# A change to a kernel

A Trainium2 kernel in raw Bass. Each change is traced through the code before it is run; then its result is given, and at the end why.

## The inputs

From the reference program:

~~~python
kernel_name = 'mk_flamingo_gated_d2_seqx_r8_6ca507'
~~~

The reference program's inputs, by name, type and shape:

~~~text
x: float32 [16, 128, 256]
ctx_2048: float32 [16, 128, 256]
mask_BxSx4224_bf0: bool [16, 128, 528]
g_xattn: float32 [2]
g_ffn: float32 [2]
L0_xattn_encoding: float32 [2, 1, 1, 256, 8]
L0_xattn_Wq: float32 [128, 128]
L0_xattn_bq: float32 [128]
L0_xattn_Wk: float32 [128, 128]
L0_xattn_bk: float32 [128]
L0_xattn_Wv: float32 [128, 128]
L0_xattn_bv: float32 [128]
L0_xattn_Wm: float32 [128, 128]
L0_xattn_bm: float32 [128]
L0_ffn_w1: float32 [1024, 256]
L0_ffn_w2: float32 [256, 1024]
L1_xattn_wq: float32 [256, 256]
L1_xattn_wk: float32 [256, 256]
L1_xattn_wv: float32 [256, 256]
L1_xattn_wo: float32 [256, 256]
L1_ffn_gate_w: float32 [8, 256]
L1_ffn_w_gate: float32 [8, 256, 176]
L1_ffn_w_up: float32 [8, 256, 176]
L1_ffn_w_down: float32 [8, 176, 256]
L1_ffn_sw_gate: float32 [256, 704]
L1_ffn_sw_up: float32 [256, 704]
L1_ffn_sw_down: float32 [704, 256]
L1_ffn_shared_gate_w: float32 [256, 1]
~~~

## The kernel

This version passes the check below. Parts that the changes do not touch are left out, as marked.

~~~python
from contextlib import ExitStack
import numpy as np
import concourse.bass as bass
from concourse import mybir
F32 = mybir.dt.float32
BF16 = mybir.dt.bfloat16
F16 = mybir.dt.float16
ALU = mybir.AluOpType
ACT = mybir.ActivationFunctionType
AX = mybir.AxisListType
P = 128
B = 16
D = 256
H, HD = 16, 8
INNER = 1024
E, I, IS = 8, 176, 704
HID = E * I + IS
NCH = -(-HID // P)
NCO = E + 1
GROUP = 4
NG = B // GROUP
EPS = 1e-5
# ... lines 23 to 26 left out
class At:
    def __init__(self, half, odd, rep=None):
        self.half, self.odd = half, odd
        self.rep = 2 * half + odd if rep is None else rep
    def plus(self, k):
        n = self.odd + k
        return At(self.half + n // 2, n % 2, self.rep + k)
    @property
    def b(self):
        return self.half * 2 + self.odd
    def count(self, per, more):
# ... lines 38 to 49 stand in the diff
    ctx = ExitStack()
    with ctx:
        def sb(name, shape, dt=F32):
            return ctx.enter_context(nc.sbuf_tensor(name, shape, dt))
        def sem(name):
            return ctx.enter_context(nc.semaphore(name))
# ... lines 56 to 69 left out
        first = Arena("first_arena", 15360)
        qst = first([2, H, D], BF16)
        kst = first([2, H, D], BF16)
        pT = first([8, 2 * D])
        vst = first([2, 2, H, 32])
# ... lines 75 to 80 stand in the diff
        w1 = second([2, INNER])
        w2 = second([8, D])
        second.at = 0
        wgu_hi = second([2, 2 * HID], F16)
        wgu_lo = second([2, 2 * HID], F16)
        third = Arena("third_arena", 9856)
# ... lines 87 to 92 left out
        third.at = 0
        kTc = third([2, 2, D])
        vc = third([2, 2, D])
        xc = third([2, D])
        xcT = third([2, 2, P])
        qTc = third([2, 2, P])
        pc = third([2, D])
        pcT = third([2, P])
# ... lines 101 to 108 stand in the diff
        self_ = third([NCH * P], rows=3 * NCO)
        sel = third([NCH * P], BF16, rows=3 * NCO)
        cT = third([B * P], BF16, rows=3 * NCO)
# ... lines 112 to 119 left out
        on = fourth([D])
        fourth.at = 0
        xT_hi = fourth([2, B * P], F16)
        xT_lo = fourth([2, B * P], F16)
        xd = fourth([2, D])
        xdT = fourth([2, 2, P])
        x_all = sb("x_all", [P, B, D])
        stat = sb("stat", [P, B, 2])
        bnst = sb("bnst", [P, 2, 6])
        agg = sb("agg", [P, 2])
        rstd = sb("rstd", [P, B])
        half_pow = sb("half_pow", [P, 2 * B])
        ident = sb("ident", [P, P])
        identb = sb("identb", [P, P], BF16)
        gates = sb("gates", [P, 4])
        tg = sb("tg", [P, 4])
        pair = [ctx.enter_context(nc.psum_tensor(f"pair{n}", [P, 1024], F32)) for n in range(3)]
        last2 = [ctx.enter_context(nc.psum_tensor(f"bank{n}", [P, 512], F32)) for n in range(6, 8)]
        bank = [pair[n // 2][:, (n % 2) * 512:(n % 2) * 512 + 512] for n in range(6)]
# ... lines 139 to 147 left out
        onesf = sb("onesf", [P, P])
# ... lines 149 to 157 left out
        den = sb("den", [P, B])
        nrm = sb("nrm", [P, 2])
# ... lines 160 to 167 stand in the diff
        cf = sb("cf", [P, B, NCO])
        cfr = sb("cfr", [P, B, NCO])
        cfp = sb("cfp", [P, B, 3, NCO], BF16)
# ... lines 171 to 176 stand in the diff
        s_xiT = sem("x_rounded_turned")
        s_xiTs = sem("x_rounded_turned_stored")
# ... lines 179 to 209 left out
        s_yC = sem("attention_output_done")
        s_xC = sem("x_updated_c")
# ... lines 212 to 218 stand in the diff
        s_xdTs = sem("xdT_stored")
        s_xr = sem("x_scaled")
        s_vb = sem("vector_step_b")
        s_ur = sem("vector_step_routing")
# ... lines 223 to 230 stand in the diff
        s_rta = sem("routing_exp_done")
        s_cT = sem("coefficients_turned")
        s_cTs = sem("coefficients_turned_stored")
        s_g = sem("gate_done")
# ... lines 235 to 241 stand in the diff
        s_x = [sem(f"x_loaded_{g}") for g in range(4)]
# ... lines 243 to 245 left out
        s_pool0 = sem("prepared_by_gpsimd")
# ... lines 247 to 278 left out
        s_apart = {e: sem(f"apart_{n}") for n, e in enumerate(
# ... lines 280 to 284 left out
        s_out = sem("stored")
# ... lines 286 to 292 stand in the diff
        o_scr = nc.dram_tensor("o_scratch", (4, 32, 4 * D), F32).ap()
        psS = pair
        psST = [bank[4], bank[5]]
        psPV = bank[6]
        psM = bank[7]
        psMb = bank[7].bitcast(BF16)
        psXT, psH = bank[7].bitcast(BF16), [pair[0][:, :], pair[1][:, :]]
# ... lines 300 to 307 stand in the diff
            def __call__(self, ins):
# ... lines 309 to 311 left out
            def wait(self):
                self.eng.wait_ge(self.s, self.base + self.n)
        def apart(eng):
            eng.sem_inc(s_apart[eng.engine], 1)
        @block.sync
        def _(sp):
# ... lines 318 to 323 left out
            sp.dma_start(ident[:, :], a["ident"]).then_inc(s_cst, 16)
# ... lines 325 to 374 left out
            def step(at):
                last, nxt, two, three = at.plus(-1), at.plus(1), at.plus(2), at.plus(3)
# ... lines 377 to 394 left out
            load_ctx(At(0, 0))
            sp.wait_ge(s_prep, 1)
            sp.wait_ge(s_pool0, 6)
            step(At(-1, 0))
            step(At(-1, 1))
# ... lines 400 to 411 stand in the diff
                    sp.wait_ge(s_oC, at.count(1, -1))
                sp.dma_start(kTc[:, at.odd, :, 0:P],
                             a["ctxT"][bass.ds(at.b, 1)].rearrange("b (c p) s -> p (b c) s", p=P))\
                  .then_inc(s_kv[at.odd], 16)
                sp.dma_start(vc[:, at.odd, 0, :], a["ctx"][bass.ds(at.b, 1)]
# ... lines 417 to 423 stand in the diff
        @block.gpsimd
        def _(pool):
            ch = Chain(pool, s_pool0)
            ch(nc.gpsimd.memset(half_pow[:, 0:B], -0.5))
            ch(nc.gpsimd.memset(half_pow[:, B:2 * B], 0.5))
            nc.gpsimd.memset(onesf[:, :], 1.0)
# ... lines 430 to 436 left out
            def split(at, w, used, ready, written):
                pool.wait_ge(used, at.count(1, 1))
                if at.rep >= 2:
                    pool.wait_ge(written[at.odd], at.half * 32)
                base = at.count(8, 4 * w)
                def done(ins, k):
# ... lines 443 to 471 left out
            nc.gpsimd.tensor_tensor(rstd[:, :], rstd[:, :], half_pow[:, 0:B], ALU.pow)\
              .then_inc(s_pool0, 1)
            pool.wait_ge(s_b0, PB_NORM)
            nc.gpsimd.tensor_tensor(tb[:, 3, :], tb[:, 3, :], half_pow[:, B:2 * B], ALU.pow)\
              .then_inc(s_pool0, 1)
            def norm_b(at):
# ... lines 478 to 480 left out
                nc.gpsimd.tensor_tensor(nrm[:, at.odd:at.odd + 1], ssq[:, at.odd:at.odd + 1],
                                        half_pow[:, B:B + 1], ALU.pow).then_inc(s_nr, 1)
            steps(pool, norm_b, 0, B, 2, 2)
# ... lines 484 to 492 stand in the diff
            nc.scalar.activation(tg[:, :], gates[:, :], ACT.Tanh).then_inc(s_act0, 1)
            def exp(at, h):
# ... lines 495 to 497 left out
                nc.scalar.activation(pT[:, h % 8, :], psST[h % 2][:, :], ACT.Exp,
                                     scale=float(HD) ** -0.5).then_inc(s_exp, 1)
            def store_o(at, pair):
# ... lines 501 to 503 left out
                nc.scalar.activation(o_sb[:, 2 * pair:2 * pair + 2, :],
                                     psPV[:, :].rearrange("p (g n) -> p g n", g=2),
                                     ACT.Copy).then_inc(s_oe, 1)
            def store_max(at, hf):
                act.wait_ge(s_mt, at.count(2, hf + 1))
                if at.rep >= 1:
                    last = at.plus(-1)
                    act.wait_ge(s_mx[last.odd][hf], last.half * 16 + 16)
                nc.scalar.activation(nmT[:, hf, :], psMb[0:16, 0:D], ACT.Copy).then_inc(s_me, 1)
# ... lines 513 to 523 left out
            def step(at):
                nxt, last = at.plus(1), at.plus(-1)
# ... lines 526 to 557 left out
            def gelu(at):
# ... lines 559 to 561 left out
                nc.scalar.activation(h1[:, :], psH[at.odd], ACT.Gelu,
                                     scale=tb[:, 6, bass.ds(at.b, 1)]).then_inc(s_g1, 1)
# ... lines 564 to 574 left out
            def store_hT(at):
# ... lines 576 to 578 left out
                nc.scalar.activation(hT[:, at.odd, :, :], psHT.rearrange("p (c s) -> p c s", c=8),
                                     ACT.Copy, bias=-ROUND).then_inc(s_hTs, 1)
            def act_b(at):
                last, nxt, two = at.plus(-1), at.plus(1), at.plus(2)
# ... lines 583 to 586 left out
                if last.real():
                    store_hT(last)
# ... lines 589 to 591 left out
            act_b(At(-1, 0))
# ... lines 593 to 600 stand in the diff
                        act.wait_ge(s_oC, nxt.count(1, -1))
                    nc.scalar.activation(vc[:, nxt.odd, 1, :], psV[:, 0:D], ACT.Copy)\
                      .then_inc(s_vCs, 1)
                if at.real():
# ... lines 605 to 607 left out
                    nc.scalar.activation(pcT[:, :, :],
                                         psTp[:, 0:D].rearrange("p (c s) -> p c s", c=2),
                                         ACT.Copy).then_inc(s_pTs, 1)
                if two.real():
                    act.wait_ge(s_xcT, two.count(1, 1))
                    if two.rep >= 2:
                        act.wait_ge(s_vC, two.count(1, -1))
                    nc.scalar.activation(xcT[:, two.odd, :, :],
                                         psTx[:, 0:D].rearrange("p (c s) -> p c s", c=2),
                                         ACT.Copy).then_inc(s_xcTs, 1)
                if at.real():
# ... lines 619 to 621 left out
                    nc.scalar.activation(oTc[:, :, :],
                                         psO[:, 0:D].rearrange("p (c s) -> p c s", c=2),
                                         ACT.Copy).then_inc(s_oCs, 1)
                if nxt.real():
                    act.wait_ge(s_mC, nxt.count(1, 1))
                    if nxt.rep >= 2:
                        act.wait_ge(s_pT, nxt.count(1, -1))
# ... lines 629 to 673 stand in the diff
            pe.wait_ge(s_prep, 3)
# ... lines 675 to 683 left out
            def project_k(at):
                pe.wait_ge(s_ctx[at.odd], at.half * 16 + 16)
# ... lines 686 to 744 left out
            def step(at):
                last, nxt, two, three = at.plus(-1), at.plus(1), at.plus(2), at.plus(3)
                old = at.plus(-2)
# ... lines 748 to 808 left out
            def turn_x(at):
                pe.wait_ge(s_xi, at.count(1, 1))
                if at.rep >= 1:
                    pe.wait_ge(s_xiTs, at.count(1, 0))
                for c in range(2):
                    ins = nc.tensor.transpose(psXT[:, c * P:c * P + P],
                                              xi[:, at.odd, c * P:c * P + P], identb[:, :])
                ins.then_inc(s_xiT, 1)
# ... lines 817 to 843 left out
            def step_b(at):
                last, old, two = at.plus(-1), at.plus(-2), at.plus(2)
                if two.real():
                    turn_x(two)
                if old.real():
                    output(old)
                if last.real():
                    turn_h(last)
                if two.real():
                    hidden(two)
            step_b(At(-1, 0))
            step_b(At(-1, 1))
            steps(pe, step_b, 0, B + 2, 4, 4)
            pe.wait_ge(s_xB, B)
# ... lines 858 to 863 stand in the diff
                        pe.wait_ge(s_qkCs, nxt.count(1, 0))
# ... lines 865 to 872 left out
                if last.real():
                    pe.wait_ge(s_oCs, last.count(1, 1))
                    if last.rep >= 1:
                        pe.wait_ge(s_xC, last.count(1, 0))
# ... lines 877 to 895 left out
                if two.real():
                    pe.wait_ge(s_xc, two.count(1, 1))
                    if two.rep >= 1:
                        pe.wait_ge(s_xcTs, two.count(1, 0))
# ... lines 900 to 903 left out
                if nxt.real():
                    pe.wait_ge(s_qkCs, nxt.count(1, 1))
                    pe.wait_ge(s_kv[nxt.odd], nxt.half * 32 + 32)
# ... lines 907 to 912 left out
                if at.real():
# ... lines 914 to 916 left out
                    for e in range(2):
                        for c in range(2):
                            ins = nc.tensor.matmul(psO[:, e * P:e * P + P],
# ... lines 920 to 1000 stand in the diff
            dve.wait_ge(s_dve, 1)
            nc.vector.memset(kst[MAXROW:MAXROW + 2, :, :, :], 1.0).then_inc(s_prep, 1)
            for b in range(B):
                if b % 4 == 0:
                    dve.wait_ge(s_x[b // 4], 16)
                nc.vector.bn_stats(bnst[:, b % 2, :], x_all[:, b, :]).then_inc(s_dve, 1)
                dve.wait_ge(s_dve, 2 + 2 * b)
                nc.vector.bn_aggr(stat[:, b, :], bnst[:, b % 2, :]).then_inc(s_dve, 1)
# ... lines 1009 to 1029 left out
            def rotate(at, w, made, used, ready):
# ... lines 1031 to 1033 left out
                for i in range(2):
                    ins = nc.vector.scalar_tensor_tensor(
# ... lines 1036 to 1061 left out
            def update(at):
                dve.wait_ge(s_wm, at.count(1, 1))
                xb = x_all[:, bass.ds(at.b, 1), :].rearrange("p b d -> p (b d)")
# ... lines 1065 to 1080 left out
            def step(at):
                old, nxt, two, three = at.plus(-2), at.plus(1), at.plus(2), at.plus(3)
# ... lines 1083 to 1161 left out
            def xb(at):
                return x_all[:, bass.ds(at.b, 1), :].rearrange("p b d -> p (b d)")
# ... lines 1164 to 1192 left out
            def step_b(at):
                old, three = at.plus(-2), at.plus(3)
# ... lines 1195 to 1197 left out
                def scale(k, make):
# ... lines 1199 to 1204 left out
                scale(1, lambda: nc.vector.tensor_reduce(col(0), h2[:, at.odd, :], AX.X, ALU.max,
                                                         apply_absolute_value=True))
# ... lines 1207 to 1248 left out
            ts(rstd[:, :], var, EPS, None, ALU.add).then_inc(s_c0, 1)
            dve.wait_ge(s_pool0, 10)
            def normal_c(at):
                if at.rep >= 2:
                    dve.wait_ge(s_xcT, at.count(1, -1))
                ts(xc[:, at.odd, :], xb(at), stat[:, bass.ds(at.b, 1), 0],
# ... lines 1255 to 1260 stand in the diff
                        dve.wait_ge(s_sC, nxt.count(1, -1))
# ... lines 1262 to 1266 left out
                if last.real():
                    dve.wait_ge(s_yC, last.count(1, 1))
                    dve.wait_ge(s_rC, last.count(1, 1))
                    nc.vector.scalar_tensor_tensor(xb(last), psYC[:, 0:D], smc[:, last.odd, 3:4],
                                                   xb(last), ALU.mult, ALU.add).then_inc(s_xC, 1)
# ... lines 1272 to 1277 left out
                if at.real():
                    dve.wait_ge(s_r0, at.count(1, 1))
                    if at.rep >= 2:
                        dve.wait_ge(s_xC, at.count(1, -1))
                    ts(smc[:, at.odd, 3:4], smc[:, at.odd, 2:3], tg[:, 1:2], None, ALU.mult)\
                        .then_inc(s_rC, 1)
                if three.real():
# ... lines 1285 to 1341 stand in the diff
            u(nc.vector.tensor_reduce(den[:, :], l8, AX.X, ALU.max))
            u.wait()
            wide = lambda t: t.unsqueeze(2).to_broadcast([P, B, E])
            tt(rk[:, 0, :, :], l8, wide(den[:, :]), ALU.subtract).then_inc(s_rt, 1)
# ... lines 1346 to 1376 left out
            u(nc.vector.tensor_copy(cfp[:, :, 0, :], cf[:, :, :]))
            u.wait()
            u(tt(cfr[:, :, :], cf[:, :, :], cfp[:, :, 0, :], ALU.subtract))
            u.wait()
# ... lines 1381 to 1404 stand in the diff
    swap = np.array([(d ^ 1) * H + hf * 8 + h for hf in range(2) for d in range(HD) for h in range(8)])
# ... lines 1406 to 1415 left out
    flat = lambda w: w.transpose(1, 0, 2).reshape(D, E * I)
    wgu = np.concatenate([flat(f("L1_ffn_w_gate")), f("L1_ffn_sw_gate"),
                          flat(f("L1_ffn_w_up")), f("L1_ffn_sw_up")], 1)
    wd = np.zeros((NCH * P, D), np.float32)
    wd[:HID] = np.concatenate([f("L1_ffn_w_down").reshape(E * I, D), f("L1_ffn_sw_down")], 0)
    expert = np.minimum(np.arange(NCH * P) // I, E)
    sel = np.tile(np.arange(NCO)[:, None] == expert[None, :], (3, 1)).astype(np.float32)
# ... lines 1423 to 1448 left out
~~~

## The check

Each version is built for the chip and then run in the instruction-level simulator with its race detector on. The run must end, and the outputs must be finite and agree with the reference within bounds. A version can fail by a data race, a semaphore race, a deadlock, NaN or inf, wrong values, a read of memory that it has not written, or a refusal by the build. The simulator fills memory that was never written with NaN and refuses most reads of bytes that still belong to an earlier tile.

## Change 1, to the kernel above

~~~diff
--- before.py
+++ after.py
@@ -38,12 +38,16 @@
         return self.half * (2 * per) + (self.odd * per + more)
     def real(self):
         return 0 <= self.rep < B
-def steps(eng, body, first, last, lead, tail):
+def steps(eng, body, first, last, lead, tail, cut=None, between=None):
     for n in range(first, lead):
         body(At(n // 2, n % 2))
-    with eng.Fori(lead // 2, (B - tail) // 2) as half:
-        body(At(half, 0, lead))
-        body(At(half, 1, lead + 1))
+    marks = [lead] + [cut] * (cut is not None) + [B - tail]
+    for k in range(len(marks) - 1):
+        if k:
+            between()
+        with eng.Fori(marks[k] // 2, marks[k + 1] // 2) as half:
+            body(At(half, 0, marks[k]))
+            body(At(half, 1, marks[k] + 1))
     for n in range(B - tail, last):
         body(At(n // 2, n % 2))
 def build(nc, a, out):
@@ -75,6 +79,10 @@
         o_sb = first([4, D])
         first.at = 0
         wgu = first([2, 2 * HID])
+        first.at = 0
+        wd_hi = first([NCH, D], F16)
+        wd_lo = first([NCH, D], F16)
+        first.at = 2 * 2 * HID
         wd = first([NCH, D])
         wC = first([4, 2, D])
         second = Arena("second_arena", 2 * 2 * HID)
@@ -101,8 +109,9 @@
         oTc = third([2, P])
         third.at = 0
         gs = third([2, 512])
-        hu = third([2, 512])
-        hd = third([3, 512])
+        hu = third([3, 512])
+        hd_hi = third([2, 512], F16)
+        hd_lo = third([2, 512], F16)
         third.at = 0
         cmp_ = third([2, B * E * E])
         third.at = 9 * 512
@@ -160,8 +169,12 @@
         tq = sb("tq", [P, 2, 8])
         smc = sb("smc", [P, 2, 4])
         wr = sb("wr", [P, 2, NCO])
+        wmp = sb("wmp", [P, 2, 8])
         wmax = sb("wmax", [P, 2])
-        wmaxr = sb("wmaxr", [1, P])
+        wmaxr = sb("wmaxr", [1, 2])
+        wsc = sb("wsc", [P, 8])
+        vard = sb("vard", [P, 2])
+        rstdd = sb("rstdd", [P, 2])
         lg = sb("lg", [P, B, NCO])
         rk = sb("rk", [P, 4, B, E])
         tri = sb("tri", [P, 2, E * E])
@@ -171,6 +184,7 @@
         s_wB = sem("ffn_weights_loaded")
         s_wC = sem("attention_weights_loaded")
         s_wD = sem("expert_weights_loaded")
+        s_wS = sem("sel_loaded")
         s_b0 = sem("prepared_b")
         s_b1 = sem("prepared_b_scalar")
         s_xi = sem("x_rounded")
@@ -212,7 +226,6 @@
         s_bnC = sem("bn_stats_done_c")
         s_stC = sem("stats_ready_c")
         s_d0 = sem("prepared_d")
-        s_d1 = sem("prepared_d_scalar")
         s_dP = sem("prepared_d_tensor")
         s_xd = sem("xd_ready")
         s_xdT = sem("xd_turned")
@@ -223,8 +236,17 @@
         s_ws = sem("weights_summed")
         s_c1 = sem("max_found_c")
         s_r0 = sem("sum_inverted_step")
+        s_vd = sem("variance_ready_d")
+        s_rsd = sem("rstd_ready_d")
+        s_wmp = sem("weight_maxima_of_pieces")
+        s_whi = sem("weights_high_parts")
+        s_wlo = sem("weights_low_parts")
+        s_sel = sem("sel_ready")
         s_xhi = sem("xT_hi_stored")
         s_xlo = sem("xT_lo_stored")
+        s_hu = sem("up_taken")
+        s_hh = sem("hidden_high_part")
+        s_hl = sem("hidden_low_part")
         s_lg = sem("logits_done")
         s_lgs = sem("logits_stored")
         s_rt = sem("routing_step")
@@ -235,7 +257,6 @@
         s_u = sem("up_done")
         s_c = sem("coefficients_spread")
         s_si = sem("silu_done")
-        s_t = sem("gate_times_up")
         s_hd = sem("hidden_ready_d")
         s_dn = sem("down_done")
         s_yD = sem("outputs_ready")
@@ -286,7 +307,7 @@
         block = ctx.enter_context(nc.Block())
         CONST_DMAS = 6
         PB_RSTD, PB_NORM, PB_DONE = 1, 2, 3
-        PD_WMAX, PD_DONE = 5, 6
+        PD_COMBINED, PD_ROW, PD_SCALES = 1, 2, 6
         RT_DONE = 2
         q_scr = [nc.dram_tensor(f"q_scratch_{u}", (2, NPART * HD, 8 * D), BF16).ap() for u in range(2)]
         k_scr = [nc.dram_tensor(f"k_scratch_{u}", (2, NPART * HD, 8 * D), BF16).ap() for u in range(2)]
@@ -300,8 +321,21 @@
         psHT = pair[2][:, :]
         psYB = bank[6]
         psTx, psTp, psQK, psV, psO, psSc, psYC = bank[0:7]
-        psTd, psLg = bank[4:6], bank[6:8]
+        psTd = bank[7]
+        psWm = bank[7]
         psG, psU, psC, acc = bank[4:6], bank[6:8], bank[0:2], pair[1][:, :]
+        GU_PIECE, DN_PIECE = 2 * 2 * HID // 8, NCH * D // 8
+        def rows_of(c):
+            return min(P, HID - (c % NCH) * P)
+        def slot(c):
+            return c % NCH % 2
+        def hu_slot(c):
+            return 2 if c % NCH == NCH - 1 else c % NCH % 2
+        def exists(g, c):
+            return c >= 0 or not (isinstance(g, int) and g == 0)
+        def wait_slot(eng, s_used, g, c):
+            if exists(g, c - 2):
+                eng.wait_ge(s_used, g * NCH + max(c - 1, min(c, 0)))
         class Chain:
             def __init__(self, eng, s):
                 self.eng, self.s, self.n, self.base = eng, s, 0, 0
@@ -400,12 +434,12 @@
             steps(sp, step, 0, B + 1, 4, 4)
             sp.wait_ge(s_xA, B)
             sp.dma_start(wC[:, :, :, :], a["wC"]).then_inc(s_wC, 16)
+            sp.dma_start(wr[:, :, :], a["wr"]).then_inc(s_wC, 16)
             sp.dma_start(wgu[:, :, :], a["wgu"]).then_inc(s_wD, 16)
             sp.dma_start(wd[:, :, :], a["wd"]).then_inc(s_wD, 16)
-            sp.dma_start(wr[:, :, :], a["wr"]).then_inc(s_wD, 16)
             sp.dma_start(tri[:, :, :], a["tri"].partition_broadcast(P)).then_inc(s_wD, 16)
             sp.wait_ge(s_xB, B)
-            sp.dma_start(self_, a["sel"]).then_inc(s_wD, 16)
+            sp.dma_start(self_, a["sel"]).then_inc(s_wS, 16)
             def load_keys(at):
                 if at.rep >= 2:
                     sp.wait_ge(s_sC, at.count(1, -1))
@@ -417,7 +451,7 @@
                              .rearrange("b s d -> (b s) d")).then_inc(s_kv[at.odd], 16)
             steps(sp, load_keys, 0, B, 2, 2)
             for g in range(NG):
-                sp.wait_ge(s_yD, g + 2)
+                sp.wait_ge(s_yD, g + 1)
                 sp.dma_start(out[GROUP * g:GROUP * g + GROUP].rearrange("b s d -> s b d"),
                              x_all[:, GROUP * g:GROUP * g + GROUP, :]).then_inc(s_out, 16)
             sp.wait_ge(s_out, 16 * NG)
@@ -484,9 +518,15 @@
             pool.wait_ge(s_c0, 1)
             nc.gpsimd.tensor_tensor(rstd[:, :], rstd[:, :], half_pow[:, 0:B], ALU.pow)\
               .then_inc(s_pool0, 1)
-            pool.wait_ge(s_d0, 1)
-            nc.gpsimd.tensor_tensor(rstd[:, :], rstd[:, :], half_pow[:, 0:B], ALU.pow)\
-              .then_inc(s_pool0, 1)
+            pool.wait_ge(s_wS, 16)
+            nc.gpsimd.tensor_copy(sel, self_).then_inc(s_sel, 1)
+            def rstd_d(at):
+                pool.wait_ge(s_vd, at.count(1, 1))
+                if at.rep >= 2:
+                    pool.wait_ge(s_xd, at.count(1, -1))
+                nc.gpsimd.tensor_tensor(rstdd[:, at.odd:at.odd + 1], vard[:, at.odd:at.odd + 1],
+                                        half_pow[:, 0:1], ALU.pow).then_inc(s_rsd, 1)
+            steps(pool, rstd_d, 0, B, 2, 2)
         @block.scalar
         def _(act):
             act.wait_ge(s_cst, 16 * CONST_DMAS)
@@ -593,8 +633,17 @@
             act_b(At(-1, 1))
             steps(act, act_b, 0, B + 1, 4, 4)
             act.wait_ge(s_xB, B)
+            flat = lambda t: t.rearrange("p a b -> p (a b)")
+            def high_part(n, at, src, dst, size, scale):
+                cols = bass.ds(at.count(size, -n * size), size)
+                nc.scalar.activation(flat(dst)[:, cols], flat(src)[:, cols], ACT.Copy,
+                                     scale=scale).then_inc(s_whi, 1)
             def act_c(at):
-                nxt, two = at.plus(1), at.plus(2)
+                nxt, two, old, older = at.plus(1), at.plus(2), at.plus(-2), at.plus(-3)
+                if older.real():
+                    act.wait_ge(s_lg, older.count(1, 1))
+                    nc.scalar.activation(lg[:, bass.ds(older.b, 1), :].rearrange("p b e -> p (b e)"),
+                                         psTd[:, D:D + NCO], ACT.Copy).then_inc(s_lgs, 1)
                 if nxt.real():
                     act.wait_ge(s_vC, nxt.count(1, 1))
                     if nxt.rep >= 2:
@@ -629,45 +678,54 @@
                     nc.scalar.activation(pc[:, nxt.odd, :], psSc[:, 0:D], ACT.Exp,
                                          bias=smc[:, nxt.odd, 0:1], scale=float(D) ** -0.5,
                                          accum_out=smc[:, nxt.odd, 1:2]).then_inc(s_eC, 1)
+                if old.real():
+                    act.wait_ge(s_xdT, old.count(1, 1))
+                    turned = psTd[:, 0:D].rearrange("p (c s) -> p c s", c=2)
+                    nc.scalar.activation(xT_hi[:, :, bass.ds(old.b * P, P)], turned, ACT.Copy)
+                    if old.rep >= 2:
+                        act.wait_ge(s_xlo, old.count(1, -1))
+                        act.wait_ge(s_lg, old.count(1, -1))
+                    nc.scalar.activation(xdT[:, old.odd, :, :], turned, ACT.Copy)\
+                      .then_inc(s_xdTs, 1)
+                if 8 <= at.rep < 12:
+                    high_part(8, at, wgu, wgu_hi, 2 * GU_PIECE, wsc[:, 2:3])
+                elif 12 <= at.rep < 16:
+                    if at.rep == 12:
+                        act.wait_ge(s_wlo, 4)
+                    high_part(12, at, wd, wd_hi, 2 * DN_PIECE, wsc[:, 3:4])
             act_c(At(-1, 0))
             act_c(At(-1, 1))
-            steps(act, act_c, 0, B, 2, 2)
-            act.wait_ge(s_xC, B)
-            act.wait_ge(s_d0, PD_WMAX)
-            nc.scalar.activation(wgu_hi[:, :, :], wgu[:, :, :], ACT.Copy, scale=wmax[:, 1:2])\
-              .then_inc(s_d1, 1)
-            def act_route(at):
-                act.wait_ge(s_xdT, at.count(1, 1))
-                for c in range(2):
-                    ins = nc.scalar.activation(xT_hi[:, c, bass.ds(at.b * P, P)],
-                                               psTd[at.odd][:, c * P:c * P + P], ACT.Copy)
-                ins.then_inc(s_xhi, 1)
-                if at.rep >= 2:
-                    act.wait_ge(s_xlo, at.count(1, -1))
-                    act.wait_ge(s_lg, at.count(1, -1))
-                nc.scalar.activation(xdT[:, at.odd, :, :],
-                                     psTd[at.odd][:, 0:D].rearrange("p (c s) -> p c s", c=2),
-                                     ACT.Copy).then_inc(s_xdTs, 1)
-                act.wait_ge(s_lg, at.count(1, 1))
-                nc.scalar.activation(lg[:, bass.ds(at.b, 1), :].rearrange("p b e -> p (b e)"),
-                                     psLg[at.odd][:, 0:NCO], ACT.Copy).then_inc(s_lgs, 1)
-            steps(act, act_route, 0, B, 2, 2)
+            steps(act, act_c, 0, B + 3, 4, 4, 8, lambda: act.wait_ge(s_d0, PD_SCALES))
             act.wait_ge(s_rt, 1)
             nc.scalar.activation(rk[:, 0, :, :], rk[:, 0, :, :], ACT.Exp).then_inc(s_rta, 1)
             nc.scalar.activation(cf[:, :, E], lg[:, :, E], ACT.Exp, scale=-1.0).then_inc(s_rta, 1)
-            for g in range(NG):
-                act.wait_ge(s_cT, g + 1)
-                nc.scalar.activation(cT[:, g * 512:g * 512 + 512],
-                                     bank[g].bitcast(BF16)[0:3 * NCO, 0:512], ACT.Copy)\
-                  .then_inc(s_cTs, 1)
-            act.sem_inc(s_si, 1)
-            with act.Fori(0, NG) as g:
+            def silu(g, c):
+                n = rows_of(c)
+                act.wait_ge(s_g, g * NCH + (c + 1))
+                wait_slot(act, s_hu, g, c)
+                nc.scalar.activation(gs[0:n, slot(c), :], psG[slot(c)][0:n, :], ACT.Silu,
+                                     scale=wsc[0:n, 0:1]).then_inc(s_si, 1)
+            def high_hidden(g, c):
+                n = rows_of(c)
+                act.wait_ge(s_hd, g * NCH + (c + 1))
+                wait_slot(act, s_dn, g, c)
+                nc.scalar.activation(hd_hi[0:n, slot(c), :], hu[0:n, hu_slot(c), :], ACT.Copy)\
+                  .then_inc(s_hh, 1)
+            def act_group(g):
                 for c in range(NCH):
-                    rows = min(P, HID - c * P)
-                    act.wait_ge(s_g, g * NCH + (c + 1))
-                    act.wait_ge(s_t, g * NCH + max(c, 1))
-                    nc.scalar.activation(gs[0:rows, c % 2, :], psG[c % 2][0:rows, :], ACT.Silu,
-                                         scale=wmax[0:rows, 0:1]).then_inc(s_si, 1)
+                    silu(g, c)
+                    if not exists(g, 0 - 1) and c == 1:
+                        for k in range(NG):
+                            act.wait_ge(s_cT, k + 1)
+                            nc.scalar.activation(cT[:, k * 512:k * 512 + 512],
+                                                 bank[k].bitcast(BF16)[0:3 * NCO, 0:512], ACT.Copy)\
+                              .then_inc(s_cTs, 1)
+                    if exists(g, c - 1):
+                        high_hidden(g, c - 1)
+            act_group(0)
+            with act.Fori(1, NG) as g:
+                act_group(g)
+            high_hidden(NG - 1, NCH - 1)
         @block.tensor
         def _(pe):
             pe.wait_ge(s_cst, 16 * CONST_DMAS)
@@ -858,6 +916,13 @@
             pe.wait_ge(s_wC, 16)
             def step_c(at):
                 last, nxt, two = at.plus(-1), at.plus(1), at.plus(2)
+                old, older = at.plus(-2), at.plus(-3)
+                if older.real():
+                    pe.wait_ge(s_xdTs, older.count(1, 1))
+                    for c in range(2):
+                        ins = nc.tensor.matmul(psTd[:, D:D + NCO], xdT[:, older.odd, c, :],
+                                               wr[:, c, :], start=(c == 0), stop=(c == 1))
+                    ins.then_inc(s_lg, 1)
                 if nxt.real():
                     pe.wait_ge(s_xcTs, nxt.count(1, 1))
                     if nxt.rep >= 1:
@@ -920,81 +985,89 @@
                                                    vc[:, at.odd, c, e * P:e * P + P],
                                                    pcT[:, c, :], start=(c == 0), stop=(c == 1))
                     ins.then_inc(s_oC, 1)
+                if old.real():
+                    pe.wait_ge(s_xd, old.count(1, 1))
+                    if old.rep >= 1:
+                        pe.wait_ge(s_lgs, old.count(1, 0))
+                    for c in range(2):
+                        ins = nc.tensor.transpose(psTd[:, c * P:c * P + P],
+                                                  xd[:, old.odd, c * P:c * P + P], ident[:, :])
+                    ins.then_inc(s_xdT, 1)
+            def largest_weights():
+                pe.wait_ge(s_d0, PD_COMBINED)
+                pe.wait_ge(s_xdTs, 6)
+                for k in range(2):
+                    ins = nc.tensor.transpose(psWm[0:1, k * P:k * P + P], wmax[:, k:k + 1],
+                                              ident[:, :])
+                ins.then_inc(s_dP, 1)
+                pe.wait_ge(s_d0, PD_ROW)
+                nc.tensor.matmul(psWm[:, D:D + 2], onesf[0:1, :], wmaxr[0:1, :],
+                                 start=True, stop=True).then_inc(s_dP, 1)
+                pe.wait_ge(s_d0, PD_SCALES)
             step_c(At(-1, 0))
             step_c(At(-1, 1))
-            steps(pe, step_c, 0, B + 1, 4, 2)
-            pe.wait_ge(s_xC, B)
-            pe.wait_ge(s_d0, 2)
-            nc.tensor.transpose(bank[0][0:1, 0:P], wmax[:, 0:1], ident[:, :]).then_inc(s_dP, 1)
-            pe.wait_ge(s_d0, 3)
-            nc.tensor.matmul(bank[0][:, 256:257], onesf[0:1, :], wmaxr[0:1, 0:1],
-                             start=True, stop=True).then_inc(s_dP, 1)
-            def turn_x(at):
-                pe.wait_ge(s_xd, at.count(1, 1))
-                if at.rep >= 2:
-                    pe.wait_ge(s_xdTs, at.count(1, -1))
-                for c in range(2):
-                    ins = nc.tensor.transpose(psTd[at.odd][:, c * P:c * P + P],
-                                              xd[:, at.odd, c * P:c * P + P], ident[:, :])
-                ins.then_inc(s_xdT, 1)
-            def logits(at):
-                pe.wait_ge(s_xdTs, at.count(1, 1))
-                if at.rep >= 2:
-                    pe.wait_ge(s_lgs, at.count(1, -1))
-                for c in range(2):
-                    ins = nc.tensor.matmul(psLg[at.odd][:, 0:NCO], xdT[:, at.odd, c, :],
-                                           wr[:, c, :], start=(c == 0), stop=(c == 1))
-                ins.then_inc(s_lg, 1)
-            def pe_route(at):
-                turn_x(at)
-                logits(at)
-            pe.wait_ge(s_wD, 16 * 5)
-            steps(pe, pe_route, 0, B, 2, 2)
-            pe.wait_ge(s_rt, RT_DONE)
-            for b in range(B):
-                ins = nc.tensor.transpose(
-                    bank[b // 4].bitcast(BF16)[0:3 * NCO, (b % 4) * P:(b % 4) * P + P],
-                    cfp[:, b, :, :].rearrange("p a e -> p (a e)"), identb[:, :])
-                if b % 4 == 3:
-                    ins.then_inc(s_cT, 1)
-            pe.wait_ge(s_cTs, NG)
-            pe.wait_ge(s_d0, PD_DONE)
-            pe.sem_inc(s_dn, 1)
-            with pe.Fori(0, NG) as g:
-                def down(c):
-                    rows = min(P, HID - c * P)
-                    pe.wait_ge(s_hd, g * NCH + (c + 2))
-                    if c == 0:
-                        pe.wait_ge(s_yD, g + 1)
-                    for n in range(GROUP):
-                        ins = nc.tensor.matmul(acc[:, n * D:n * D + D],
-                                               hd[0:rows, c % 3, n * P:n * P + P],
-                                               wd[0:rows, c, :], start=(c == 0 and n % 2 == 0),
-                                               stop=(c == NCH - 1), skip_group_check=True)
-                    ins.then_inc(s_dn, 1)
+            steps(pe, step_c, 0, B + 3, 4, 4, 8, largest_weights)
+            def gate_up(g, c):
+                n = rows_of(c)
+                for ps, first_col, free, done in ((psG, 0, s_si, s_g), (psU, HID, s_hu, s_u)):
+                    wait_slot(pe, free, g, c)
+                    if n < P:
+                        apart(pe)
+                    k = 0
+                    for d in range(2):
+                        cols = slice(first_col + c * P, first_col + c * P + n)
+                        for w, x in ((wgu_hi, xT_hi), (wgu_hi, xT_lo), (wgu_lo, xT_hi)):
+                            ins = nc.tensor.matmul(ps[slot(c)][0:n, :], w[:, d, cols],
+                                                   x[:, d, bass.ds(g * 512, 512)],
+                                                   start=(k == 0), stop=(k == 5))
+                            k += 1
+                    ins.then_inc(done, 1)
+            def spread(g, c):
+                wait_slot(pe, s_hd, g, c)
+                apart(pe)
+                first_token, unit = (g * 512, c * P) if c >= 0 else (g * 512 - 512, (c + NCH) * P)
+                nc.tensor.matmul(psC[slot(c)], sel[:, unit:unit + P],
+                                 cT[:, bass.ds(first_token, 512)], start=True, stop=True)\
+                  .then_inc(s_c, 1)
+            def down(g, c):
+                n, chunk = rows_of(c), c % NCH
+                pe.wait_ge(s_hl, g * NCH + (c + 1))
+                if chunk == 0 and exists(g, -1):
+                    pe.wait_ge(s_yD, g)
+                for t in range(GROUP):
+                    tokens = slice(t * P, t * P + P)
+                    for k, (h, w) in enumerate(((hd_hi, wd_hi), (hd_lo, wd_hi), (hd_hi, wd_lo))):
+                        ins = nc.tensor.matmul(acc[:, t * D:t * D + D], h[0:n, slot(c), tokens],
+                                               w[0:n, chunk, :],
+                                               start=(chunk == 0 and t % 2 == 0 and k == 0),
+                                               stop=(chunk == NCH - 1 and k == 2),
+                                               skip_group_check=True)
+                ins.then_inc(s_dn, 1)
+            def pe_group(g):
                 for c in range(NCH):
-                    rows = min(P, HID - c * P)
-                    for ps, first_col, free, done in ((psG, 0, s_si, s_g), (psU, HID, s_t, s_u)):
-                        pe.wait_ge(free, g * NCH + max(c, 1))
-                        if rows < P:
-                            apart(pe)
-                        k = 0
-                        for d in range(2):
-                            cols = slice(first_col + c * P, first_col + c * P + rows)
-                            for w, x in ((wgu_hi, xT_hi), (wgu_hi, xT_lo), (wgu_lo, xT_hi)):
-                                ins = nc.tensor.matmul(ps[c % 2][0:rows, :], w[:, d, cols],
-                                                       x[:, d, bass.ds(g * 512, 512)],
-                                                       start=(k == 0), stop=(k == 5))
-                                k += 1
-                        ins.then_inc(done, 1)
-                    pe.wait_ge(s_hd, g * NCH + max(c, 1))
-                    apart(pe)
-                    nc.tensor.matmul(psC[c % 2], sel[:, c * P:c * P + P],
-                                     cT[:, bass.ds(g * 512, 512)], start=True, stop=True)\
-                      .then_inc(s_c, 1)
-                    if c >= 1:
-                        down(c - 1)
-                down(NCH - 1)
+                    gate_up(g, c)
+                    if not exists(g, -1) and c == 1:
+                        pe.wait_ge(s_rt, RT_DONE)
+                        for b in range(B):
+                            ins = nc.tensor.transpose(
+                                bank[b // 4].bitcast(BF16)[0:3 * NCO, (b % 4) * P:(b % 4) * P + P],
+                                cfp[:, b, :, :].rearrange("p a e -> p (a e)"), identb[:, :])
+                            if b % 4 == 3:
+                                ins.then_inc(s_cT, 1)
+                        pe.wait_ge(s_cTs, NG)
+                    if exists(g, c - 1):
+                        spread(g, c - 1)
+                    if exists(g, c - 2):
+                        down(g, c - 2)
+            pe.wait_ge(s_sel, 1)
+            pe.wait_ge(s_wlo, 8)
+            pe.wait_ge(s_xlo, B)
+            pe_group(0)
+            with pe.Fori(1, NG) as g:
+                pe_group(g)
+            spread(NG - 1, NCH - 1)
+            down(NG - 1, NCH - 2)
+            down(NG - 1, NCH - 1)
         @block.vector
         def _(dve):
             nc.vector.memset(kst[:, :, :, :].bitcast(F32), 0.0).then_inc(s_dve, 1)
@@ -1255,6 +1328,7 @@
                    rstd[:, bass.ds(at.b, 1)], ALU.subtract, ALU.mult).then_inc(s_xc, 1)
             def step_c(at):
                 last, nxt, three = at.plus(-1), at.plus(1), at.plus(3)
+                old, older = at.plus(-2), at.plus(-3)
                 if nxt.real():
                     dve.wait_ge(s_qkC, nxt.count(1, 1))
                     if nxt.rep >= 2:
@@ -1285,57 +1359,74 @@
                     normal_c(three)
                 if last.real():
                     stats_2(last, s_bnC)
+                if older.real():
+                    dve.wait_ge(s_xdTs, older.count(1, 1))
+                    cols = bass.ds(older.b * P, P)
+                    tt(xT_lo[:, :, cols], xdT[:, older.odd, :, :], xT_hi[:, :, cols],
+                       ALU.subtract).then_inc(s_xlo, 1)
+                if old.real():
+                    normal_d(old)
                 if nxt.real():
                     dve.wait_ge(s_sC, nxt.count(1, 1))
                     nc.vector.tensor_reduce(mxc[:, nxt.odd:nxt.odd + 1], psSc[:, 0:D], AX.X,
                                             ALU.max, negate=True).then_inc(s_c1, 1)
                 if last.real():
                     stats_3(last, s_bnC, s_stC)
+                    if last.rep >= 2:
+                        dve.wait_ge(s_rsd, last.count(1, -1))
+                    ts(vard[:, last.odd:last.odd + 1], agg[:, 1:2], EPS, None, ALU.add)\
+                        .then_inc(s_vd, 1)
                 if nxt.real():
                     dve.wait_ge(s_c1, nxt.count(1, 1))
                     if nxt.rep >= 2:
                         dve.wait_ge(s_eC, nxt.count(1, -1))
                     ts(smc[:, nxt.odd, 0:1], mxc[:, nxt.odd:nxt.odd + 1], float(D) ** -0.5, None,
                        ALU.mult).then_inc(s_mC, 1)
+                if 0 <= at.rep < 8:
+                    if at.rep == 0:
+                        dve.wait_ge(s_wD, 48)
+                    for k, w, size in ((0, wgu, GU_PIECE), (1, wd, DN_PIECE)):
+                        ins = nc.vector.tensor_reduce(wmp[:, k, bass.ds(at.b, 1)],
+                                                      flat(w)[:, bass.ds(at.count(size, 0), size)],
+                                                      AX.X, ALU.max, apply_absolute_value=True)
+                    ins.then_inc(s_wmp, 1)
+                elif 8 <= at.rep < 12:
+                    low_part(8, at, wgu, wgu_hi, wgu_lo, 2 * GU_PIECE, wsc[:, 2:3], 0)
+                elif 12 <= at.rep < 16:
+                    low_part(12, at, wd, wd_hi, wd_lo, 2 * DN_PIECE, wsc[:, 3:4], 4)
+            flat = lambda t: t.rearrange("p a b -> p (a b)")
+            def low_part(n, at, src, high, low, size, scale, done):
+                cols = bass.ds(at.count(size, -n * size), size)
+                dve.wait_ge(s_whi, at.count(1, 1 - n + done))
+                nc.vector.scalar_tensor_tensor(flat(low)[:, cols], flat(src)[:, cols], scale,
+                                               flat(high)[:, cols], ALU.mult, ALU.subtract)\
+                  .then_inc(s_wlo, 1)
+            def largest_weights():
+                dve.wait_ge(s_wmp, 8)
+                nc.vector.tensor_reduce(wmax[:, :], wmp[:, :, :], AX.X, ALU.max).then_inc(s_d0, 1)
+                dve.wait_ge(s_dP, 1)
+                nc.vector.tensor_reduce(wmaxr[:, :], psWm[0:1, 0:D]
+                                        .rearrange("p (k n) -> p k n", k=2), AX.X, ALU.max)\
+                  .then_inc(s_d0, 1)
+                dve.wait_ge(s_dP, 2)
+                ts(wsc[:, 0:2], psWm[:, D:D + 2], 1e-30, None, ALU.max).then_inc(s_d0, 1)
+                dve.wait_ge(s_d0, 3)
+                nc.vector.reciprocal(wsc[:, 2:4], wsc[:, 0:2]).then_inc(s_d0, 1)
+                ts(wsc[:, 6:7], wsc[:, 0:1], wsc[:, 0:1], 2.0, ALU.mult, ALU.mult)\
+                    .then_inc(s_d0, 1)
+                dve.wait_ge(s_d0, 5)
+                ts(wsc[:, 4:5], wsc[:, 2:3], 0.5, None, ALU.mult)
+                ts(wsc[:, 5:6], wsc[:, 6:7], wsc[:, 1:2], None, ALU.mult).then_inc(s_d0, 1)
+            def normal_d(at):
+                dve.wait_ge(s_rsd, at.count(1, 1))
+                if at.rep >= 2:
+                    dve.wait_ge(s_xdT, at.count(1, -1))
+                ts(xd[:, at.odd, :], xb(at), stat[:, bass.ds(at.b, 1), 0],
+                   rstdd[:, at.odd:at.odd + 1], ALU.subtract, ALU.mult).then_inc(s_xd, 1)
             normal_c(At(0, 0))
             step_c(At(-1, 0))
             step_c(At(-1, 1))
-            steps(dve, step_c, 0, B + 1, 4, 4)
-            dve.wait_ge(s_stC, B)
-            ts(rstd[:, :], var, EPS, None, ALU.add).then_inc(s_d0, 1)
-            dve.wait_ge(s_wD, 16 * 5)
-            nc.vector.tensor_reduce(wmax[:, 0:1], wgu.rearrange("p c n -> p (c n)"), AX.X, ALU.max,
-                                    apply_absolute_value=True).then_inc(s_d0, 1)
-            dve.wait_ge(s_dP, 1)
-            nc.vector.tensor_reduce(wmaxr[:, 0:1], bank[0][0:1, 0:P], AX.X, ALU.max)\
-              .then_inc(s_d0, 1)
-            dve.wait_ge(s_dP, 2)
-            ts(wmax[:, 0:1], bank[0][:, 256:257], 1e-30, None, ALU.max).then_inc(s_d0, 1)
-            dve.wait_ge(s_d0, 4)
-            nc.vector.reciprocal(wmax[:, 1:2], wmax[:, 0:1]).then_inc(s_d0, 1)
-            dve.wait_ge(s_d1, 1)
-            for c in range(2):
-                nc.vector.scalar_tensor_tensor(wgu_lo[:, c, :], wgu[:, c, :], wmax[:, 1:2],
-                                               wgu_hi[:, c, :], ALU.mult, ALU.subtract)
-            nc.vector.tensor_copy(sel, self_).then_inc(s_d0, 1)
-            dve.wait_ge(s_pool0, 11)
-            def normal_d(at):
-                if at.rep >= 2:
-                    dve.wait_ge(s_xdT, at.count(1, -1))
-                ts(xd[:, at.odd, :], xb(at), stat[:, bass.ds(at.b, 1), 0],
-                   rstd[:, bass.ds(at.b, 1)], ALU.subtract, ALU.mult).then_inc(s_xd, 1)
-            def step_r(at):
-                if at.plus(1).real():
-                    normal_d(at.plus(1))
-                if at.real():
-                    dve.wait_ge(s_xdTs, at.count(1, 1))
-                    cols = bass.ds(at.b * P, P)
-                    for c in range(2):
-                        ins = tt(xT_lo[:, c, cols], xdT[:, at.odd, c, :],
-                                 xT_hi[:, c, cols], ALU.subtract)
-                    ins.then_inc(s_xlo, 1)
-            step_r(At(-1, 1))
-            steps(dve, step_r, 0, B, 2, 2)
+            steps(dve, step_c, 0, B + 3, 4, 4, 8, largest_weights)
             u = Chain(dve, s_ur)
             dve.wait_ge(s_lgs, B)
             l8 = lg[:, :, 0:E]
@@ -1381,24 +1472,38 @@
             u(nc.vector.tensor_copy(cfp[:, :, 1, :], cfr[:, :, :]))
             u.wait()
             tt(cfp[:, :, 2, :], cfr[:, :, :], cfp[:, :, 1, :], ALU.subtract).then_inc(s_rt, 1)
-            for s_credit in (s_t, s_hd, s_yD):
-                dve.sem_inc(s_credit, 1)
-            with dve.Fori(0, NG) as g:
+            def take_up(g, c):
+                n = rows_of(c)
+                dve.wait_ge(s_si, g * NCH + (c + 1))
+                dve.wait_ge(s_u, g * NCH + (c + 1))
+                nc.vector.scalar_tensor_tensor(hu[0:n, hu_slot(c), :], psU[slot(c)][0:n, :],
+                                               wsc[0:n, 4:5], gs[0:n, slot(c), :],
+                                               ALU.mult, ALU.mult).then_inc(s_hu, 1)
+            def weigh(g, c):
+                n, h = rows_of(c), hu[0:rows_of(c), hu_slot(c), :]
+                dve.wait_ge(s_hu, g * NCH + (c + 1))
+                dve.wait_ge(s_c, g * NCH + (c + 1))
+                tt(h, h, psC[slot(c)][0:n, :], ALU.mult).then_inc(s_hd, 1)
+                dve.wait_ge(s_hh, g * NCH + (c + 1))
+                tt(hd_lo[0:n, slot(c), :], h, hd_hi[0:n, slot(c), :], ALU.subtract)\
+                    .then_inc(s_hl, 1)
+            def add_group(g, first_batch):
+                dve.wait_ge(s_dn, g * NCH)
+                xg = x_all[:, bass.ds(first_batch, GROUP), :].rearrange("p b d -> p (b d)")
+                nc.vector.scalar_tensor_tensor(xg, acc, wsc[:, 5:6], xg, ALU.mult, ALU.add)\
+                  .then_inc(s_yD, 1)
+            def dve_group(g):
                 for c in range(NCH):
-                    rows = min(P, HID - c * P)
-                    dve.wait_ge(s_si, g * NCH + (c + 2))
-                    dve.wait_ge(s_u, g * NCH + (c + 1))
-                    nc.vector.scalar_tensor_tensor(hu[0:rows, c % 2, :], psU[c % 2][0:rows, :],
-                                                   wmax[0:rows, 0:1], gs[0:rows, c % 2, :],
-                                                   ALU.mult, ALU.mult).then_inc(s_t, 1)
-                    dve.wait_ge(s_t, g * NCH + (c + 2))
-                    dve.wait_ge(s_c, g * NCH + (c + 1))
-                    dve.wait_ge(s_dn, g * NCH + max(c - 1, 1))
-                    tt(hd[0:rows, c % 3, :], hu[0:rows, c % 2, :], psC[c % 2][0:rows, :],
-                       ALU.mult).then_inc(s_hd, 1)
-                dve.wait_ge(s_dn, g * NCH + (NCH + 1))
-                xg = x_all[:, bass.ds(g * GROUP, GROUP), :].rearrange("p b d -> p (b d)")
-                tt(xg, acc, xg, ALU.add).then_inc(s_yD, 1)
+                    take_up(g, c)
+                    if exists(g, c - 1):
+                        weigh(g, c - 1)
+                    if c == 1 and exists(g, -1):
+                        add_group(g, g * GROUP - GROUP)
+            dve_group(0)
+            with dve.Fori(1, NG) as g:
+                dve_group(g)
+            weigh(NG - 1, NCH - 1)
+            add_group(NG, (NG - 1) * GROUP)
 def host_arrays(i):
     f = lambda n: np.asarray(i[n])
     qk = np.array([d * H + hf * 8 + h for hf in range(2) for d in range(HD) for h in range(8)])
~~~

### Trace

1. The diff in order.
 - `steps` gains `cut` and `between`.
 - First arena: `wd_hi` and `wd_lo` are laid over `wgu`.
 - Third arena: `hu` has 3 slots, with new `hd_hi` and `hd_lo`; `cmp_` keeps offset 0.
 - New small buffers `wmp`, `wsc`, `vard`, `rstdd`; `wmaxr` is `[1,2]`.
 - Semaphores: `s_wS`, `s_vd`, `s_rsd`, `s_wmp`, `s_whi`, `s_wlo`, `s_sel`, `s_hu`, `s_hh`, `s_hl` are added; `s_d1` and `s_t` go.
 - PSUM: `psTd` and `psWm` are `bank[7]`; `psG` stays banks 4-5, `psU` banks 6-7, `psC` banks 0-1, `acc` `pair[1]`.
 - SP: `wr` moves to `s_wC`, `sel` to `s_wS`; output waits drop by one.
 - GpSimd copies `sel` and computes `rstdd` per batch.
 - ACT, PE and DVE: routing input work and weight splitting move into `step_c`. The expert loop is skewed, with group 0 peeled and started before routing ends.

2. Space. HID = 2112, NCH = 17. `wgu` takes 8448 floats. `wd_hi` and `wd_lo` take 2176 each, so 4352, inside `wgu`. `wd` ends at 12800 and `wC` at 14848, below 15360. Third arena: `gs` 0-1024, `hu` to 2560, `hd_hi` to 3072, `hd_lo` to 3584. `self_` starts at 4608 and ends at 6784, `sel` ends at 7872, `cT` at 8896, below 9856. All fit.

3. Is `wgu` still live when `wd_hi` overwrites it? At rep 12 ACT does `act.wait_ge(s_wlo, 4)`, meaning all four pieces (2 * 1056 = 2112 columns each) are already split. `low_part` waits for its own high part. The DVE maxima read `wgu` earlier, before `s_d0` reaches 6. Ordered.

4. The cut at 8. PE waits `s_d0` >= 1 and `s_xdTs` >= 6. ACT's body at rep 7 turns old = 5, giving 6 increments, and copies logits 4 before that. Bank 7 is therefore free for `psWm`. DVE has `s_wmp` = 8 after rep 7. `s_d0` runs 1 (combined), 2 (row), 3 (clamp), 4 and 5, then 6. ACT and PE leave on 6. No cycle here.

5. The per-batch `psTd` traffic. PE's turn of `old` waits `s_lgs` at count(1,0), so for old = 15 it waits for 15 copies. Logits for batch 15 are issued in the body at rep 18 after `s_xdTs` >= 16. They write `psTd[:, D:D + NCO]` in bank 7. ACT reads them with `act.wait_ge(s_lg, ...)` = 16 and increments `s_lgs` to 16.

6. What makes PE wait for that last read? After `steps`, PE has `s_sel` >= 1, `s_wlo` >= 8, `s_xlo` >= 16. `s_xlo` 16 comes from DVE's subtraction, which waits only on `s_xdTs` 16, an event before the logits of batch 15. `gate_up(0, 0)` writes banks 4 and 6. `gate_up(0, 1)` writes `psU[1]`, bank 7, and its `wait_slot(pe, s_hu, 0, 1)` tests `exists(0, -1)`, which is False, so nothing is waited for. The `s_rt` wait stands after this `gate_up`. The matmul into bank 7 and ACT's logit read of bank 7 are unordered. In practice 18 matmuls of 512 columns go first, so the read normally wins, but no semaphore says so. The Trainium skill's page "PSUM — Partial Sum Buffer" says accesses by two engines to one bank and quadrant need a semaphore between them.

7. Banks 4-6 at the same boundary. `psO` was released through `s_oCs`. `psYC` of batch 15 is read by DVE's update at rep 16, earlier on DVE's strict FIFO queue than the `s_xlo` 16 that PE awaits. These close.

8. ACT in group 0. Its order is: `act.wait_ge(s_rt, 1)`, two Exp instructions, then `silu(0, 0)`. That waits `s_g` >= 1, and `wait_slot` is empty because `exists(0, -2)` is False. It writes `gs[0:128, 0, :]`, floats 0-511 of the third arena. `silu(0, 1)` writes 512-1023.

9. Who else owns those floats? `third.at = 0` precedes `cmp_ = third([2, B*E*E])`, floats 0-2047, since B*E*E = 1024. It is the routing scratch for expert comparisons. DVE increments `s_rt` to 1 right after the subtraction of `den`. The printed lines up to there do not touch `cmp_`; the ranking stands in the left-out lines 1346 to 1376, before `cf` is split. Those exact instructions are unseen, but a buffer of shape B*E*E beside `tri` has no other printed place.

10. Does anything hold `silu(0, 0)` until the ranking ends? The old ACT code waited for `s_cT`, which PE raised only after `s_rt` = `RT_DONE` (2), so all routing was over before `gs` was written. The new code puts that wait after `silu` of chunk 1. `s_g` = 1 needs only `s_sel`, `s_wlo` and `s_xlo`. None of these covers work after `s_rt` = 1. The reverse order also fails: a DVE wait on `s_rta` would be met by the Exps before `silu`. A gate needs about six 512-column matmuls, while ranking is many 1024-element vector steps, so the write likely falls inside the ranking.

11. The remaining loop. For group g and c = 0, `wait_slot` gives g*17 + max(-1, 0) = g*17, covering chunk 16 in slot 0. For c = -1 it gives g*17 - 1, which covers chunk 14. `hu_slot(16)` = 2 avoids slot 0, used by chunk 0 of the next group. `add_group` waits `s_dn` >= g*17; the downs of chunks 15 and 16 are issued at c = 0 and 1, and DVE adds at c = 1. `down` for chunk 0 then waits `s_yD` >= g. PE's group 0 transposes need only DVE routing, which precedes `take_up`. No deadlock. SP's `s_yD` >= g + 1 matches the removed credit.

12. Weighing. Two unordered pairs arise from starting group 0 early: `gs` over `cmp_`, which timing probably makes real, and bank 7 between PE's `psU[1]` write and ACT's last logit copy, whose lines are all printed. The run should reach a conflicting access during routing, before wrong numbers could be compared. Space, weight split and slot counts hold. The forecast is a data race.

Verdict before the run: it fails with a data race (chance of passing: 10 in 100).

### Result

The version failed with a semaphore race.

~~~text
SemaphoreRace: PE (I-4388) waits for semaphore $101 attention_weights_loaded >= 16, which can be met by SP (I-512) (incremented it to 16) and also by SP (I-513) (incremented it to 32): on hardware the wait may pass after either.
~~~

## Trying a fix

PE's `pe.wait_ge(s_wC, 16)` is the wait named, on semaphore $101. The change moved the load of `wr` from `s_wD` to `s_wC`, so SP I-512 (`wC`) and I-513 (`wr`) each add 16, for a total of 32. Neither load waits for the other, so 16 need not mean that `wC` has landed, nor that `wr` has. The wait must count both: 32. `s_wD` already does so (three loads, 48), and `s_wS` has one load.

Two faults named in steps 6 and 9 remain and are mended too. PE needs `s_lgs` at `B` before bank 7 is reused. `cmp_` likely serves the left-out ranking; moved to floats 2560-4608, it avoids `gs` and `hu`, and meets only `hd_hi` and `hd_lo`, written after routing.

~~~diff
--- before.py
+++ after.py
@@ -113,5 +113,5 @@
         hd_hi = third([2, 512], F16)
         hd_lo = third([2, 512], F16)
-        third.at = 0
+        third.at = 5 * 512
         cmp_ = third([2, B * E * E])
         third.at = 9 * 512
@@ -914,5 +914,5 @@
             steps(pe, step_b, 0, B + 2, 4, 4)
             pe.wait_ge(s_xB, B)
-            pe.wait_ge(s_wC, 16)
+            pe.wait_ge(s_wC, 32)
             def step_c(at):
                 last, nxt, two = at.plus(-1), at.plus(1), at.plus(2)
@@ -1063,4 +1063,5 @@
             pe.wait_ge(s_wlo, 8)
             pe.wait_ge(s_xlo, B)
+            pe.wait_ge(s_lgs, B)
             pe_group(0)
             with pe.Fori(1, NG) as g:
~~~

At 32 both loads have landed, so the wait has one meaning. `s_lgs` reaches 16 from ACT's last `act_c` body, which needs only PE work issued earlier, so no cycle arises. `cmp_` takes 2048 floats and ends at 4608, where `self_` begins; its older tenants there are phase C tiles whose last reads precede routing. The risk left is a further race in unprinted lines or an fp16 bound in the new split. Chance of passing: 77 in 100.

The patched version failed with a data race.

~~~text
RaceCondition: Single-core race (core 0)
WRITE(third_arena) without proper synchronization with prior op READ(third_arena) which is DVE instruction #940, but this WRITE is only synchronized with DVE instructions through #939.
Prior Instruction I-8264 : DVE TensorTensor wait:S[hidden_high_part]>=1 out=[dt.float16@third_arena_set+6144:[[19712, 128], [1, 512]]] in=[dt.float32@third_arena_set+1024:[[9856, 128], [1, 512]], dt.float16@third_arena_set+5120:[[19712, 128], [1, 512]]] op=AluOpType.subtract  update:S[hidden_low_part]++1
[cut]
~~~

### A second try, on top of the first

The first fault is gone and another, which it hid, now shows. DVE #940, I-8264, waits for `s_hh` at 1: it is the subtraction of `weigh(0, 0)`, which reads `hu` slot 0 (offset 1024) and `hd_hi`. The cut message does not name the write. It matches `take_up(0, 2)`, which refills slot 0. Its waits reach DVE only through `silu(0, 2)`, issued after `high_hidden(0, 0)`, which waited for `s_hd` at 1, the multiply #939. Nothing covers #940, and queue order alone is no completion.

`take_up` must wait for the subtraction two chunks back: `s_hl` at `g * NCH + (c - 1)`. `wait_slot` would ask `g * NCH` at c = 0, which is raised only by the later `weigh(g, -1)`: a deadlock.

~~~diff
--- before.py
+++ after.py
@@ -1476,4 +1476,6 @@
             def take_up(g, c):
                 n = rows_of(c)
+                if exists(g, c - 2):
+                    dve.wait_ge(s_hl, g * NCH + (c - 1))
                 dve.wait_ge(s_si, g * NCH + (c + 1))
                 dve.wait_ge(s_u, g * NCH + (c + 1))
~~~

At each chunk, `weigh` two chunks back stands earlier in DVE's order, so its count is always reachable; at c = 0 the count is `g * NCH - 1`, met in the group before. Slot 2 of chunk 16 is covered too. The other buffers of the loop are guarded: `gs` by `s_hu`, `hd_hi` and `hd_lo` through `s_dn`. What remains is the loop's later groups and the fp16 accuracy, neither reached yet. Chance of passing: 84 in 100.

The patched version passed the check.

The run confirms the patch on this check, not on a chip, and it cures the fault. No run tested the `s_lgs` wait or the `cmp_` move alone, and the latter rests on a guess at left-out ranking lines. "meets only `hd_hi` and `hd_lo`" omits `xcT` to `oTc`, which the try itself later calls phase C tiles; any tiles that the left-out lines 87 to 92 lay there are not seen. "only through `silu(0, 2)`" is false: `s_u` also leads back, through PE's `s_hu` wait, to `take_up(0, 0)`. At chunks 0, 1 and 16 the `s_hl` count exceeds the slot's need.

## Why change 1 failed

For DMA loads on one semaphore, an increment that a wait did not count is safe only when ordered after the wait or after the counted ones; the increment of the `wr` load, which waits for neither PE nor the `wC` load, is neither. The Trainium skill's DMA page adds that engine completions of two such DMAs mix. Before the change `wr` counted on `s_wD`, waited for at `16 * 5` for five DMAs.

On a chip stale weights are possible but probably rare, since both loads are issued before SP's own wait on `s_xB` and PE waits for `s_xB` first; not run.

For the second fault, the check wants a completed read before the same engine rewrites the slot. VectorE's queue is strict FIFO, and no run shows that on a chip the rewrite could overtake the subtraction's read. Formerly PE's `down(c)` waited for the last reader of `hu` before issuing the gate and up of chunk c + 2.

The trace in hindsight. Step 1 recorded that `wr` moves to `s_wC`, and no later step visited it. Setting the two increments beside the unchanged PE wait would have shown the fault, which PE meets before its first `step_c`, far ahead of routing. Step 12 thus forecast a data race and did not name this fault.

The two faults that the trace named were not reported by any run: the first run stopped earlier, and both were mended in the first try. In the patched version `cmp_` runs from 2560 to 4608, clear of `gs` and just below `self_`, and the last logit copy from bank 7 precedes group 0. Whether either would have been flagged is not run.

The data race that did appear was a different one. Step 11 checked which `hu` slots are shared, and step 12 held that slot counts hold, but neither asked what orders DVE's rewrite of a slot after its own subtraction. The subtraction is new, and the skewed loop issues `down(g, c - 2)`, which waits for it, only after the gate and up of chunk c.

To carry over. When a DMA is moved to another semaphore, go through every wait left unchanged on that semaphore: each increment that the wait does not count must be ordered after the wait or after the increments that it counts. When a loop is skewed, find again what completes the last read of each slot before its next write, on the same engine too.
